# Rescheduling the second-norm pipeline (transposes, second inputs, hi/lo parts), moving the column and bound PSUM scratch to another bank, and issuing two down-projection loads earlier

A Trainium2 kernel in raw Bass, reviewed for correctness before it was run.

## The reference

~~~python
import numpy as np
import jax
import jax.numpy as jnp
def _softmax(x, axis=-1):
    return jax.nn.softmax(x, axis=axis)
def _gelu(x):
    return jax.nn.gelu(x, approximate=True)
def _silu(x):
    return jax.nn.silu(x)
def _sigmoid(x):
    return jax.nn.sigmoid(x)
def _layernorm(x, axis=-1, eps=1e-05):
    m = jnp.mean(x, axis=axis, keepdims=True)
    v = jnp.var(x, axis=axis, keepdims=True)
    return (x - m) / jnp.sqrt(v + eps)
def _scatter_add(tgt, idx, src, axis=0):
    return tgt.at[idx].add(src)
def _segment_sum(src, seg, n):
    return jax.ops.segment_sum(src, seg, n)
kernel_name = 'mk_adaln_d1_jaxref_r4_dd7f69'
def setup_inputs(seed: int=0):
    np.random.seed(seed)
    _w = jnp.asarray
    def _L0_attn_setup():
        import jax, jax.numpy as jnp
        import numpy as np
        BH = 32
        BW = 32
        key = jax.random.key(seed)
        k1, k2, k3, k4 = jax.random.split(key, 4)
        B, S, K, N = (2, 512, 1024, 1024)
        data = jax.random.normal(k1, (B, S, K), dtype=jnp.float32)
        weight = jax.random.normal(k2, (N, K), dtype=jnp.float32) * 0.02
        bias = jax.random.normal(k3, (N,), dtype=jnp.float32) * 0.02
        Nb, Kb = (N // BH, K // BW)
        block_on = jax.random.uniform(k4, (Nb, Kb)) < 0.3
        mask = jnp.repeat(jnp.repeat(block_on, BH, axis=0), BW, axis=1).astype(jnp.int32)
        return {'data': data, 'mask': mask, 'weight': weight, 'bias': bias}
    _L0_attn_in = _L0_attn_setup()
    def _L0_ffn_setup():
        import jax, jax.numpy as jnp
        import numpy as np
        D_MODEL = 1024
        D_FF = 2752
        def _dequant_matmul(x, w_int, s):
            w = w_int.astype(jnp.float32) * s
            return x @ w.T
        key = jax.random.key(seed)
        ks = jax.random.split(key, 7)
        x = jax.random.normal(ks[0], (4, 512, D_MODEL), dtype=jnp.float32)
        gate_w = jax.random.randint(ks[1], (D_FF, D_MODEL), -128, 128, dtype=jnp.int32)
        up_w = jax.random.randint(ks[2], (D_FF, D_MODEL), -128, 128, dtype=jnp.int32)
        down_w = jax.random.randint(ks[3], (D_MODEL, D_FF), -128, 128, dtype=jnp.int32)
        gate_s = jax.random.uniform(ks[4], (D_FF, 1), dtype=jnp.float32) * 0.01
        up_s = jax.random.uniform(ks[5], (D_FF, 1), dtype=jnp.float32) * 0.01
        down_s = jax.random.uniform(ks[6], (D_MODEL, 1), dtype=jnp.float32) * 0.01
        return {'x': x, 'gate_w': gate_w, 'gate_s': gate_s, 'up_w': up_w, 'up_s': up_s, 'down_w': down_w, 'down_s': down_s}
    _L0_ffn_in = _L0_ffn_setup()
    _L0_c = _w((lambda *s: np.random.randn(*s).astype(np.float32) * 0.05)(1, 1024))
    _L0_wmod = _w((lambda *s: np.random.randn(*s).astype(np.float32) * 0.05)(1024, 6 * 1024) * 1024 ** (-0.5))
    _d = {'L0_attn_data': _L0_attn_in['data'], 'L0_attn_mask': _L0_attn_in['mask'], 'L0_attn_weight': _L0_attn_in['weight'], 'L0_attn_bias': _L0_attn_in['bias'], 'L0_ffn_gate_w': _L0_ffn_in['gate_w'], 'L0_ffn_gate_s': _L0_ffn_in['gate_s'], 'L0_ffn_up_w': _L0_ffn_in['up_w'], 'L0_ffn_up_s': _L0_ffn_in['up_s'], 'L0_ffn_down_w': _L0_ffn_in['down_w'], 'L0_ffn_down_s': _L0_ffn_in['down_s'], 'L0_c': _L0_c, 'L0_wmod': _L0_wmod}
    _x0 = _d['L0_attn_data']
    _d['L0_attn_data'] = jax.random.normal(jax.random.fold_in(jax.random.key(seed), 1), (1, 2048, 1024), dtype=_x0.dtype)
    del _x0
    return _d
def reference(L0_attn_data, L0_attn_mask, L0_attn_weight, L0_attn_bias, L0_ffn_gate_w, L0_ffn_gate_s, L0_ffn_up_w, L0_ffn_up_s, L0_ffn_down_w, L0_ffn_down_s, L0_c, L0_wmod):
    def _L0_attn_ref(data, mask, weight, bias):
        import jax, jax.numpy as jnp
        import numpy as np
        BH = 32
        BW = 32
        N, K = weight.shape
        Nb, Kb = (N // BH, K // BW)
        bm = mask.reshape(Nb, BH, Kb, BW).sum(axis=(1, 3)) > 0
        wb = weight.reshape(Nb, BH, Kb, BW) * bm[:, None, :, None].astype(weight.dtype)
        w = wb.reshape(N, K)
        out = jnp.einsum('bsk,nk->bsn', data, w) + bias
        return out
    def _L0_ffn_ref(x, gate_w, gate_s, up_w, up_s, down_w, down_s):
        import jax, jax.numpy as jnp
        import numpy as np
        D_MODEL = 1024
        D_FF = 2752
        def _dequant_matmul(x, w_int, s):
            w = w_int.astype(jnp.float32) * s
            return x @ w.T
        batch, seq_len, hidden = x.shape
        x_flat = x.reshape(-1, hidden).astype(jnp.float32)
        gate = _dequant_matmul(x_flat, gate_w, gate_s)
        up = _dequant_matmul(x_flat, up_w, up_s)
        h = jax.nn.silu(gate) * up
        out = _dequant_matmul(h, down_w, down_s)
        return out.astype(x.dtype).reshape(batch, seq_len, hidden)
    x = L0_attn_data
    mod = (_silu(L0_c) @ L0_wmod).reshape(L0_c.shape[0], 6, 1, -1)
    sa, ca, ga, sb, cb, gb = (mod[:, 0], mod[:, 1], mod[:, 2], mod[:, 3], mod[:, 4], mod[:, 5])
    ga = (2 * (ga >= 0) - 1) * jnp.maximum(jnp.abs(ga), 0.25)
    gb = (2 * (gb >= 0) - 1) * jnp.maximum(jnp.abs(gb), 0.25)
    h = _layernorm(x, axis=-1) * (1 + ca) + sa
    x = x + ga * _L0_attn_ref(h, L0_attn_mask, L0_attn_weight, L0_attn_bias)
    h = _layernorm(x, axis=-1) * (1 + cb) + sb
    x = x + gb * _L0_ffn_ref(h, L0_ffn_gate_w, L0_ffn_gate_s, L0_ffn_up_w, L0_ffn_up_s, L0_ffn_down_w, L0_ffn_down_s)
    return x
_drawn_inputs = setup_inputs
def setup_inputs(seed=0):
    import zlib
    import numpy as np
    out = dict(_drawn_inputs(seed))
    spreads = {}
    factors = {'L0_attn_bias': 7.937}
    for name, (base, spread) in spreads.items():
        noise = np.random.default_rng([zlib.crc32(name.encode()), seed]).standard_normal(out[name].shape)
        drawn = base * np.exp(spread * noise) if base else spread * noise
        out[name] = jnp.asarray(drawn.astype(out[name].dtype))
    for name, factor in factors.items():
        out[name] = (out[name] * factor).astype(out[name].dtype)
    return out
~~~

## The kernel before

This version passed the check below.

Parts that the change does not touch are left out, as marked.

~~~python
from contextlib import ExitStack
import concourse.bass as bass
from concourse import mybir
F32 = mybir.dt.float32
F16 = mybir.dt.float16
I32 = mybir.dt.int32
ALU = mybir.AluOpType
ACT = mybir.ActivationFunctionType
AXX = mybir.AxisListType.X
P = 128
EPS = 1e-5
GATE_FLOOR = 0.25
def adaln_kernel(nc, data, mask, weight, bias, gate_w, gate_s, up_w, up_s, down_w, down_s, c_in, wmod, out):
    T, D = data.shape[1], data.shape[2]
    F = gate_w.shape[0]
    Q = 32
    A = P // Q
    KT = D // P
    KA = D // A
    NT = T // P
    H = 512
    FT = F // P
    FL = F - FT * P
    FA = FT * Q
    assert FL == P // 2 and FT % 2 == 1 and D == 2 * H and KA == KT * Q and NT == 16 and FT == 21
    NB = D // Q
    LO = 2048.0
    W_MAX = 128.0
    SMALL = 232
    LAST = NT - 1
    NBLK = 2
    NJ = 4
    NC = 7
    HE = NC * 2 * H
    B11, B21, T1, B22, T3, T2, T4 = range(NC)
    A11, A12, S3, A22, S1, S2, S4 = range(NC)
    NPR = FT // 2
    ORDER = [A11, S3, A12, A22, S1, S2, S4]
    W11, W21, WT3, W22, WT1, WT2, WT4 = range(NC)
    F_FROM = [0, 8, 16]
    F_SIZE = [8, 8, 5]
    x_v = data.rearrange("o (n p) d -> (o n) p d", p=P)
    out_v = out.rearrange("o (n p) d -> (o n) p d", p=P)
    x1_d = nc.dram_tensor("x1_scratch", (NT, P, D), F32).ap()
    bc_d = nc.dram_tensor("combos_scratch", (2, P, HE), F16).ap()
    h2_d = nc.dram_tensor("h2_scratch", (NBLK * NJ, P, NPR * NC * 2 * P), F16).ap()
    h2_v = h2_d.rearrange("(b j) p (i m e) -> b i p j m e", b=NBLK, i=NPR, m=NC)
    hl_d = nc.dram_tensor("h2_left_scratch", (NBLK * NJ, P, 2, 3, P), F16).ap()
    hl_v = hl_d.rearrange("(b j) p h s t -> b h p j (s t)", b=NBLK)
    wd_d = nc.dram_tensor("down_scratch", (P, NC, 4, NPR, P), F16).ap()
    wl_d = nc.dram_tensor("down_left_scratch", (P, 2, 3, H), F16).ap()
# ... lines 52 to 58 left out
    with ExitStack() as ctx:
        ctx.enter_context(nc.allow_non_contiguous_dma(reason="the scales of the weights, once, 22 KB"))
        def sem(name):
            return ctx.enter_context(nc.semaphore(name))
        small = ctx.enter_context(nc.sbuf_tensor("small", [P, SMALL], F32))
        ident = ctx.enter_context(nc.sbuf_tensor("ident", [P, P], F32))[:, :]
        WORK = nc.sbuf_bytes_remaining // 64 * 64
        work = ctx.enter_context(nc.sbuf_tensor("work", [P, WORK // 4], F32))
# ... lines 67 to 72 left out
        SLOT_B = NC * H * 2
        O_BC0 = 0
        O_WC = O_BC0 + NJ * 2 * HE
        O_STG = O_WC + 3 * SLOT_B
        O_TRN = O_STG + 2 * 4 * D
        O_GBS = O_TRN + 4 * D
        O_X = O_GBS + 4 * D
        O_STAGE = O_X + 3 * 2 * HE
# ... lines 81 to 85 left out
        PLACE = [0, 1, 3, 2]
# ... lines 87 to 95 left out
        O_XT = o
        xt = [at(o + 4 * D * k, 4 * D) for k in range(2)]
        o += 2 * 4 * D
        O_XG = o
# ... lines 100 to 107 left out
        O_HF = o
# ... lines 109 to 112 left out
        O_GA = o
# ... lines 114 to 123 left out
        O_TRNB = O_X1 + SLOT_B
        trn_b = at(O_TRNB, 4 * D, I32)
        O_KEEP = O_TRNB + 4 * D
        O_S4 = O_KEEP + 8 * H
        out_s4 = at(O_S4, 4 * H, F16).rearrange("p (j m s t) -> p m s j t", j=NJ, m=1, s=2)
        O_SLICE = O_S4 + 4 * H
# ... lines 130 to 142 left out
        SLICE_GROUP = 3
        SLICE_W = 2 * NPR * D // 2
        HB = 2 * NPR * NC * 2 * P
        QL = 4 * (NT // 2) - 1
        HQ = H // 2
        O_H2 = [0, O_X + 3 * SLICE_W]
        O_WD = {W11: HB, W21: HB + SLICE_W, WT2: O_STG, WT1: O_SLICE, WT3: O_X, W22: O_X + SLICE_W, WT4: O_X + 2 * SLICE_W}
        h2i = [at(oh, HB, F16).rearrange("p (i m s t) -> p i m s t", i=NPR, m=NC, s=2) for oh in O_H2]
        O_HL = [O_STG + SLICE_W, O_H2[1] + HB]
        hli = [at(oh, 2 * 6 * P, F16).rearrange("p (h s t) -> p h s t", h=2, s=3) for oh in O_HL]
        wd = [at(O_WD[m], SLICE_W, F16).rearrange("p (q i d) -> p i q d", q=4, i=NPR) for m in range(NC)]
        O_WL = O_WC + SLOT_B
# ... lines 155 to 160 left out
        PIECE = KT * H
# ... lines 162 to 166 left out
        o += 4 * NB * KT
        assert o + 2 * 4 * D <= O_GBS and O_X + 4 * KT * D + 2 * 4 * D + 4 * PIECE == O_R2
        mst = [b_[:, D * k:D * (k + 1)].bitcast(I32) for b_ in (late, unit16[4]) for k in range(4)]
        wst = [mid[:, D * k:D * (k + 1)] for k in range(4)] + [ga, gab] + [at(o + 4 * D * k, 4 * D) for k in range(2)]
# ... lines 171 to 185 left out
        NF = FT + 1
# ... lines 187 to 195 left out
        rstd = [[cols(1)] * 6, [cols(1) for _ in range(6)]]
        mhalf = cols(1)
        eps = cols(1)
        one = cols(1)
        two = cols(1)
        share = cols(1)
        bmx = cols(4)
        bma = cols(4)
        bdiag = cols(4)
        brow = cols(1)
        b1, g1, p1, s1, i1, b2, u2, p2, s2, i2 = (cols(1) for _ in range(10))
        pA = ctx.enter_context(nc.psum_tensor("pA", [P, 4, H], F32))
        pB = ctx.enter_context(nc.psum_tensor("pB", [P, 4, H], F32))
        z1T, z2T = pB[:, 0:2, :], pB[:, 2:4, :]
        colp = pB[:, 2, 0:2 * KT]
        colp2 = pA[:, 0, 0:2 * KT]
        boundT, boundp = pA[:, 0, P:2 * P], pA[:, 0, 3 * P:3 * P + 4]
        sump = [pB[:, 3, 4 * NB * g:4 * NB * (g + 1)] for g in range(2)]
        rowsum = [pA[:, 0, :], pA[:, 2, :], pA[:, 1, :]]
        turned = [pA[:, 1, :], pA[:, 3, :], pA[:, 0, :], pA[:, 2, :]]
        turned_low = [pA[:, 1, :], pA[:, 3, :], pB[:, 0, :], pB[:, 1, :]]
        def turned_at(u):
            return (turned if u < KT else turned_low)[u % 4]
        def move_rows(u):
            half, r = u % 2, TURNS[u // 2]
            return (wT[:, 4 * half:4 * half + 4, P * r:P * (r + 1)], turned_at(u).rearrange("p (c n) -> p c n", n=P))
        rowp = [pB[:, 2:4, :].rearrange("p h n -> p (h n)"), pB[:, 2:4, :].rearrange("p h n -> p (h n)")]
        bank = [pA[:, k, :] for k in range(4)] + [pB[:, k, :] for k in range(4)]
        run_bank, one_bank, five_bank = [bank[0], bank[3]], [bank[1], bank[4]], [bank[2], bank[5]]
        tail_bank = [bank[6], bank[7]]
        drun, done_, dfive = (bank[6], bank[7]), (bank[0], bank[1]), (bank[2], bank[3])
        consts_set = sem("consts_set")
# ... lines 228 to 240 left out
        slice_summed = sem("slice_summed")
        bounds_turned = sem("bounds_turned")
        bounds_max = sem("bounds_max")
        bma_copied = sem("bma_copied")
        m_loaded = [sem(f"m_loaded{r}") for r in range(KT)]
        w_loaded = [sem(f"w_loaded{r}") for r in range(KT)]
# ... lines 247 to 256 left out
        gb_ready = sem("gb_ready")
        bounds_in = sem("bounds_in")
        bounds_out = sem("bounds_out")
        dve_step = sem("dve_step")
# ... lines 261 to 318 left out
        SUMMED = [1, 4, 5, 6, 7, 8, 9]
        ROWS = [0, 2, 3]
        TURNS = [0, 2, 1, 3, 4, 6, 5, 7]
        SK = 3
        GROUPS = [(c, b) for b in range(2) for c in range(SK)]
        GROUPS += [(c, b) for c in range(SK, FT - SK) for b in range(2)]
        GROUPS += [(c, b) for b in range(2) for c in range(FT - SK, FT)]
        NG = len(GROUPS)
        TAIL_BEFORE = {GROUPS.index((FT - 1, 0)): 0, NG - 2: 1}
        NWC = 4
        def last_group_of(c):
            return max(k for k, (cc, _) in enumerate(GROUPS) if cc == c)
        EARLY = 2 * SK
        UNITS = [("gu", c, g) for c in range(SK) for g in range(2)]
        DOWN = [("dnl", 0, 0)] + [("dn", d + 4 * h, f) for d in range(4) for f in range(len(F_SIZE)) for h in range(2)]
        NDN = len(DOWN)
        DOWN_FROM = 13
        turned_in = {}
        FREE = {4: 4, 5: 5, 6: 6}
# ... lines 338 to 346 left out
        NUNIT = len(UNITS)
        assert NUNIT == 2 * FT + 1 + NDN
        UNIT_INC = 16 * A
# ... lines 350 to 354 left out
        def trn_of(u):
            return trn_b if u >= EARLY and u % 2 else trn_a
        dn_index = {u: n for n, u in enumerate(w for w in range(NUNIT) if UNITS[w][0] in ("dn", "dnl"))}
        TAIL_UNIT = [k[0] for k in UNITS].index("tail")
        def down_stores(n):
            return sum(0 if kind == "dn" and d < 4 else 2 if f == 2 else 1 for kind, d, f in DOWN[:n])
        OUTS = {"even": (A11, S3), "odd": (A12, A22, S1, S2, S4), "plain": (A12, A22)}
        STORES = {A11: (out_even, even_stored), A12: (out_a, a_stored), S1: (out_s12, s12_stored), S4: (out_s4, s4_stored)}
        HOME = {A11: A11, S3: A11, A12: A12, A22: A12, S1: S1, S2: S1, S4: S4}
# ... lines 364 to 368 left out
        def stores_before(g, home, blk=None):
            return sum(1 + (kind_of(i) == "plain") for i in range(g)
                       if home in OUTS[kind_of(i)] and blk in (None, GROUPS[i][1]))
        def groups_before(g, kind):
            return sum(1 for i in range(g) if kind_of(i) == kind)
        def partner(g):
            c, b = GROUPS[g]
            return GROUPS.index((c - 1, b))
        def value_of(g, m):
            b = GROUPS[g][1]
            if m in (S3, S4):
                return gate[1]
            if m == A11:
                return keep[b][0]
            if m in (S1, S2):
                return keep[b][m == S1]
            return up[m == A22]
        MID = {3: 0, 6: 1, 7: 3, 8: 5, 9: 6, **{t: t - 2 for t in range(10, NT + 1)}}
        END = {6: 2, 7: 4, 9: 7}
        SUMS_AT = {6: 1, 7: 3, 8: 5, 10: 7, **{t: t - 2 for t in range(11, LAST + 1, 2)}}
        NCONST = 13
        block = ctx.enter_context(nc.Block())
        def par(t):
            return t % 2
        def place(t):
            return t if t < 6 else t % 2
        def x1_of(t):
            return x1_late[t - 2] if 2 <= t < 6 else x1[t % 2]
        def hf_of(r):
            return hf_late if r in (2, 3) else hf
        def tb_of(r):
            return tb_late if r in (2, 3) else tb
        def wait_summed(eng, m):
            n = SUMMED.index(m) + 1
            eng.wait_ge(dve_summed, n + sum(1 for k in SUMMED[:n] if 6 <= k < 10))
        def mask_rows(eng, r, masked):
            w = wst[r].rearrange("p (b i) -> p b i", i=Q)
            bits = msum[:, NB * r:NB * (r + 1)].rearrange("p (b o) -> p b o", o=1).to_broadcast([P, NB, Q])
            eng.tensor_tensor(w, w, bits, ALU.mult).then_inc(masked, 1)
        def combos_of(t):
# ... lines 409 to 427 left out
        def store_tail(sp, blk, half):
            sp.wait_ge(tail_ready, 2 * blk + half + 1)
            sp.dma_start(hl_v[blk, half][:, :, 2 * P:3 * P], tail_out[half].rearrange("p (j t) -> p j t", j=NJ)).then_inc(tail_stored, 16)
        DOWN_ORDER = [1, 2, 6, 5, 7, 4, 3]
        def down_count(q, product):
            return NC * q + DOWN_ORDER.index(product) + 1
        RESULTS = [(0, 0), (1, 1), (1, 0), (0, 1)]
# ... lines 435 to 438 left out
        def _(sp):
# ... lines 440 to 494 left out
            sp.wait_ge(w_turned, 2 * KT)
            sp.dma_start(gab, bias.rearrange("(o n) -> o n", o=1).to_broadcast([P, D])).then_inc(bias_loaded, 16)
            load_piece(8)
            load_piece(9)
# ... lines 499 to 523 left out
            def load_h2(q):
# ... lines 525 to 528 left out
                sp.dma_start(hli[q % 2].rearrange("p h s t -> p (h s t)"),
                             hl_d[stored_pair(q)].rearrange("p h s t -> p (h s t)")).then_inc(h2_loaded[q % 2], 16)
            def load_wd(m):
                sp.dma_start(at(O_WD[m], SLICE_W, F16), wd_d[:, m].rearrange("p q i d -> p (q i d)")).then_inc(wd_loaded[m], 16)
            def load_x1(e):
                if e >= 4:
                    sp.wait_ge(res_stored[e % 4], 16 * (e // 4))
                n, h = result_at(e)
                sp.dma_start(io[e % 4], x1_d[n, :, h * H:(h + 1) * H]).then_inc(x1_loaded[e % 4], 16)
            group_of = {u: g for g, us in turned_in.items() for u in us}
            for g in range(NG + 1):
                k = g - SLICE_GROUP + 1
                if 2 <= k < KT:
                    sp.wait_ge(slice_summed, k - 1)
                    sp.dma_start(gb_slice[k % 2], mod_v[:, k, 5 * D:6 * D]).then_inc(slice_loaded[k % 2], 16)
                elif k == KT:
                    sp.wait_ge(slice_summed, KT - 1)
                    sp.dma_start(down_s_row, down_s.rearrange("n o -> o n").to_broadcast([P, D])).then_inc(down_s_loaded, 16)
                if g in TAIL_BEFORE:
                    for half in range(2):
                        store_tail(sp, TAIL_BEFORE[g], half)
                loads = [u for u in range(EARLY + 2, NUNIT) if g < NG and group_of[u - 2] == g]
                for u in loads[:1]:
                    load_unit(u)
                if g:
                    store_outs(sp, g - 1, A11 if kind_of(g - 1) == "even" else A12)
                if g and kind_of(g - 1) == "odd":
                    store_outs(sp, g - 1, S1)
                for u in loads[1:]:
                    load_unit(u)
                if g and kind_of(g - 1) == "odd":
                    store_outs(sp, g - 1, S4)
                if g == SLICE_GROUP - 1:
                    sp.wait_ge(lo_ready, NT)
                    sp.wait_ge(hi_ready, NT)
                    for k in range(2):
                        sp.dma_start(gb_slice[k % 2], mod_v[:, k, 5 * D:6 * D]).then_inc(slice_loaded[k % 2], 16)
                if g == last_of_blk[0] + 1:
                    sp.wait_ge(p3_done, last_of_blk[0] + 1)
                    sp.wait_ge(tail_done, 2)
                    sp.wait_ge(unit_cast, NUNIT)
                    wait_h2_stored(0)
                    load_h2(0)
                    sp.wait_ge(down_stored, 16 * down_stores(NDN))
                    for m in (W11, W21, WT2):
                        load_wd(m)
                if g == NG - 1:
                    sp.wait_ge(tail_ready, 4)
                    load_wd(WT1)
                    sp.dma_start(wl.rearrange("p c k d -> p (c k d)"), wl_d.rearrange("p c k d -> p (c k d)")).then_inc(wl_loaded, 16)
                    sp.wait_ge(p3_done, NG)
                    for m in (WT3, WT4, W22):
                        load_wd(m)
                    for k in range(2):
                        sp.wait_ge(x1_stored[k], 16 * (NT - 4) // 2)
                    sp.wait_ge(x1_late_stored, 16 * 4)
                    for e in range(4):
                        load_x1(e)
            wait_h2_stored(1)
            load_h2(1)
            for e in range(QL + 1):
                n, h = result_at(e)
                if e == QL:
                    for part in range(2):
                        cs = slice(HQ * part, HQ * (part + 1))
# ... lines 594 to 599 left out
                if e + 4 <= QL:
                    load_x1(e + 4)
                if e % 4 == 3 and e // 4 + 2 < NT // 2:
                    load_h2(e // 4 + 2)
            for k in range(4):
# ... lines 605 to 607 left out
        def _(pool):
            pool.memset(small[:, :], 0.0).then_inc(consts_set, 1)
            pool.memset(ident, 0.0).then_inc(consts_set, 1)
            pool.memset(blk1, 0.0).then_inc(consts_set, 1)
            pool.wait_ge(consts_set, 3)
            pool.affine_select(out=ident, in_=ident, compare_op=ALU.not_equal, fill=1.0, base=0,
                               pattern=[[-1, P]], channel_multiplier=1).then_inc(consts_set, 1)
            for a in range(A):
# ... lines 616 to 618 left out
            pool.wait_ge(consts_set, 8)
            for v, value in ((mhalf, -0.5), (eps, EPS), (one, 1.0), (two, 2.0), (share, 1.0 / P)):
                pool.memset(v, value).then_inc(consts_set, 1)
            pool.wait_ge(consts_set, NCONST)
# ... lines 623 to 709 left out
            def combine_down(u):
# ... lines 711 to 713 left out
                if kind == "dnl":
                    pool.tensor_tensor(dlast[:, D:D + H], dlast[:, 0:H], dlast[:, H:D], ALU.subtract).then_inc(down_combined, 1)
                    pool.wait_ge(down_combined, 1)
                    pool.dma_start(wl_d[:, 1].rearrange("p k d -> p (k d)"), dlast).then_inc(down_stored, 16)
                    return
                k = F_SIZE[f] // 2
                w = dcast[:, :, 0:k]
                pool.tensor_tensor(w[:, WT1], w[:, WT3], w[:, W11], ALU.subtract).then_inc(down_combined, 1)
                pool.wait_ge(down_combined, n + 1)
                pool.tensor_tensor(w[:, WT3], w[:, W22], w[:, WT3], ALU.subtract).then_inc(down_combined, 1)
                pool.tensor_tensor(w[:, WT2], w[:, W22], w[:, WT1], ALU.subtract).then_inc(down_combined, 1)
                pool.wait_ge(down_combined, n + 3)
                pool.tensor_tensor(w[:, WT4], w[:, W21], w[:, WT2], ALU.subtract).then_inc(down_combined, 1)
# ... lines 727 to 731 left out
                if f == 2:
                    pool.dma_start(wl_d[:, 0, :, P * (d - 4):P * (d - 3)], dleft).then_inc(down_stored, 16)
            def down_steps(unit):
                kind, d, f = unit
# ... lines 736 to 752 left out
        def _(act):
# ... lines 754 to 787 left out
            for u in range(KT, 2 * KT):
                move_row_half(u)
            def second_input(r):
                act.wait_ge(t_done[1], r + 1)
                if r in (4, 5):
# ... lines 793 to 795 left out
                shift_scale(hf_of(r)[par(r)].rearrange("p (c t) -> p c t", c=KT), z2T_c, 1).then_inc(hf_ready, 1)
            def hi_part(r):
                dst = combos_of(r)
                hf0, hf1 = hf_of(r)
# ... lines 800 to 815 left out
            def cast_unit(u):
                kind, c, g = UNITS[u]
                act.wait_ge(unit_turned, u + 1)
                if kind == "gu":
                    if c == NWC - 1 and g == 0:
                        for k in range(2):
                            act.wait_ge(x1_stored[k], 16 * (NT - 4) // 2)
                        act.wait_ge(z_done[1], NT)
                    if c >= NWC and g == 0:
                        act.wait_ge(p3_done, last_group_of(c - NWC) + 1)
                    dst = wc[c % NWC][:, (A11, S3)[g]:(A11, S3)[g] + 2]
                    act.activation(dst.rearrange("p m c f -> p (m c f)"), trn_of(u), ACT.Copy).then_inc(unit_cast, 1)
                elif kind == "tail":
                    act.wait_ge(p3_done, last_group_of(c - NWC) + 1)
                    act.activation(wc[c % NWC][:, 0:2].rearrange("p m c f -> p (m c f)"), trn_of(u), ACT.Copy)\
                       .then_inc(unit_cast, 1)
                elif kind == "dn":
                    act.wait_ge(down_stored, 16 * down_stores(dn_index[u]))
                    n, far = F_SIZE[g], int(c >= 4)
                    src = trn_of(u)[:, 0:n * P].rearrange("p (c d) -> p c d", d=P)
                    if n % 2:
                        act.activation(dleft[:, far], src[:, n - 1], ACT.Copy)
                    src = trn_of(u)[:, 0:n // 2 * 2 * P].rearrange("p (i o d) -> p o i d", o=2, d=P)
                    act.activation(dcast[:, 2 * far:2 * far + 2, 0:n // 2], src, ACT.Copy)\
                       .then_inc(unit_cast, 1)
                else:
                    act.wait_ge(gb_ready, 1)
                    act.activation(dlast[0:FL, 0:D], trn_of(u)[0:FL, :], ACT.Copy)
                    act.activation(dlast[FL:P, 0:D], trn_of(u)[FL:P, :], ACT.Copy, scale=1.0 / LO).then_inc(unit_cast, 1)
            evacuate(0)
            turn_out(2)
            evacuate(1)
            for t in range(2, NT + 1):
                if 11 <= t <= LAST and t != 13:
                    hi_part(t - 3)
                if t <= LAST - 1:
                    turn_out(t + 1)
                if t == 13:
                    hi_part(t - 3)
                if t == 5:
                    act.wait_ge(cols2_ready, 2)
                    second_input(0)
                    hi_part(0)
                if t in (6, 7):
                    r = 2 * t - 11
                    second_input(r)
                    second_input(r + 1)
                    hi_part(r)
                    hi_part(r + 1)
                if t == 8:
                    second_input(5)
                    hi_part(5)
                if t == 9:
                    second_input(6)
                    hi_part(6)
                    second_input(7)
                if t == 10:
                    hi_part(7)
                if 10 <= t <= LAST:
                    second_input(t - 2)
                if 9 <= t < 9 + EARLY:
                    cast_unit(t - 9)
            def take(dst, src):
                return act.activation(dst, src, ACT.Copy)
            def hi_of(g, m):
                kind = kind_of(g)
                if m in (S1, S2, S4):
                    act.wait_ge(s_ready, 3 * groups_before(g, "odd") + (S1, S2, S4).index(m) + 1)
                elif m == S3:
                    act.wait_ge(s3_ready, groups_before(g, "even") + 1)
                else:
# ... lines 887 to 889 left out
                if stores_before(g, home):
                    act.wait_ge(stored, 16 * stores_before(g, home))
                if m == S4 and g < SK:
                    act.wait_ge(lo_ready, NT)
                k = [x for x in ORDER if HOME[x] == home].index(m)
# ... lines 895 to 901 left out
            def tail_of(blk, half):
# ... lines 903 to 905 left out
                if n:
                    act.wait_ge(tail_ready, n)
                if n >= 2:
                    act.wait_ge(tail_stored, 16 * (n - 1))
# ... lines 910 to 915 left out
            act.wait_ge(xg_ready, NT)
            for g in range(NG + 1):
                k = g % 2
                outs = OUTS[kind_of(g - 1)] if g else ()
# ... lines 920 to 969 left out
        def _(pe):
            def transpose(L, t):
# ... lines 972 to 978 left out
                last.then_inc(t_done[L], 1)
            def attend(t, h, ks=range(KT)):
                if h == 0 and ks[0] == 0:
                    pe.wait_ge(hT1_ready, t + 1)
                    if t in (2, 3):
                        pe.wait_ge(evacuated, t - 1)
                    elif t >= 4:
                        pe.wait_ge(pair_free, t - 3)
                for c in ks:
                    last = pe.matmul(pA[:, 2 * par(t) + h, :], hT1[par(t)][:, c, :], wT[:, c, h * H:(h + 1) * H],
                                     start=(c == 0), stop=(c == KT - 1))
                if h == 1 and c == KT - 1:
                    last.then_inc(attn_done, 1)
            def columns(v, dst):
                if v < 2:
                    pe.wait_ge(row_copied, 2 * v + 1)
# ... lines 995 to 1029 left out
            def turn_rows(n):
# ... lines 1031 to 1035 left out
                for half in range(2):
                    u = 2 * n + half
                    if 4 <= u < KT:
                        pe.wait_ge(wT_by_dve, u - 3)
                    elif u in (10, 11):
                        pe.wait_ge(hT1_ready, 2)
                    elif u >= 12:
                        pe.wait_ge(wT_ready, u - 7)
                    for c in range(4):
                        d = 4 * half + c
                        last = pe.transpose(turned_at(u)[:, P * c:P * (c + 1)], wst[r][:, P * d:P * (d + 1)], ident)
                    last.then_inc(w_turned, 1)
            pe.wait_ge(consts_set, NCONST)
            transpose(0, 0)
            pe.wait_ge(silu_c_done, 1)
            row_sum(0)
            columns(0, colp[:, 0:KT])
            row_sum(1)
            row_sum(2, range(0, 5))
            mask_total_of(0)
            row_sum(2, range(5, KT))
            columns(1, colp[:, KT:2 * KT])
            for n in range(4):
                turn_rows(n)
            transpose(0, 1)
            pe.wait_ge(wT_by_dve, 4)
            pe.wait_ge(wT_ready, 4)
            attend(0, 0, range(0, 3))
            mask_total_of(1)
            attend(0, 0, range(3, KT))
            turn_rows(4)
            for n in range(5, KT):
                attend(1, 0, range(2 * n - 10, 2 * n - 8))
                turn_rows(n)
            attend(1, 0, range(6, KT))
            pe.wait_ge(wT_ready, 2 * KT - 4)
            attend(0, 1)
            pe.wait_ge(mask_bits, 2)
            pe.wait_ge(cols1_ready, 2)
            gate_row(2, rowp[0])
            transpose(0, 2)
            attend(1, 1)
            for t in range(2, NT + 1):
                if t == 6:
                    pe.wait_ge(bma_copied, 1)
                if t <= LAST:
                    attend(t, 0)
                if t == 5:
                    pe.wait_ge(pair_free, 3)
                    for v in (3, 4):
                        columns(v, colp2[:, KT * (v - 3):KT * (v - 2)])
                if t <= LAST - 1:
                    transpose(0, t + 1)
                if t == 3:
                    pe.wait_ge(ga_ready, 1)
                if t in MID:
                    transpose(1, MID[t])
                if t == 5:
                    attend(t, 1, range(0, 4))
                    pe.wait_ge(bounds_in, 4)
                    pe.transpose(boundT[0:4, :], bmx, ident).then_inc(bounds_turned, 1)
                    attend(t, 1, range(4, 6))
                    pe.wait_ge(bounds_max, 2)
                    pe.matmul(boundp, one[0:4].to_broadcast([4, P]), bdiag[0:4], start=True, stop=True)\
                      .then_inc(bounds_out, 1)
                    attend(t, 1, range(6, KT))
                elif t <= LAST:
                    attend(t, 1)
                if t in END:
                    transpose(1, END[t])
            def product(ps, b, w, terms, first, done):
                n = len(terms)
                for i, (m, mv_) in enumerate(terms):
                    for c in range(KT // 2):
                        for s in range(2):
                            begin = first and i == 0 and c == 0 and s == 0
                            last = pe.matmul(ps, w[:, m, c], bc[b][:, mv_, s, c], start=begin,
                                             stop=(i == n - 1 and c == KT // 2 - 1 and s == 1), skip_group_check=True)
                last.then_inc(done, 1)
            def third(g):
                c, b = GROUPS[g]
                pe.wait_ge(up2_ready, g + 1)
                product(five_bank[g % 2], b, wc[c % NWC], [(S4, B22)], False, p3_done)
            def tail(blk):
                pe.wait_ge(unit_cast, TAIL_UNIT + 1)
                w = wc[FT % NWC]
                if blk:
                    pe.wait_ge(tail_ready, 2)
                product(tail_bank[0], blk, w, [(0, B11), (1, B21)], True, tail_done)
                product(tail_bank[1], blk, w, [(0, B11), (0, T1), (1, B22)], True, tail_done)
            for g in range(NG):
                c, b = GROUPS[g]
                k, w = g % 2, wc[c % NWC]
# ... lines 1129 to 1131 left out
                if g == 0:
                    pe.wait_ge(lo_ready, 2 * NJ)
                    pe.wait_ge(hi_ready, 2 * NJ)
                    pe.wait_ge(pair_free, LAST - 2)
                if g == 1:
                    pe.wait_ge(pair_free, NT - 2)
                    pe.wait_ge(hT1_ready, NT)
                if g == SK:
# ... lines 1140 to 1142 left out
                if g >= 2:
                    pe.wait_ge(snap3_ready, g - 1)
                product(run_bank[k], b, w, [(A11, B11)], True, p1_done)
                if g:
                    third(g - 1)
# ... lines 1148 to 1154 left out
                if g == 0:
                    pe.wait_ge(pair_free, NT - 2)
                if g >= 2:
                    pe.wait_ge(gate2_ready, g - 1)
# ... lines 1159 to 1166 left out
            third(NG - 1)
            def down_product(q, banks, am, bm, first=True, left=None, last=True):
                h, hl = h2i[q % 2], hli[q % 2]
                am = ORDER.index(am)
# ... lines 1171 to 1206 left out
            NQ = NT // 2
            for q in range(NQ):
                if q == 0:
                    pe.wait_ge(tail_ready, 4)
                    for m in (W11,):
                        pe.wait_ge(wd_loaded[m], 16)
# ... lines 1213 to 1216 left out
                if q == 0:
                    pe.wait_ge(gate1_ready, NG)
                    pe.wait_ge(up1_ready, NG)
                    pe.wait_ge(wd_loaded[W21], 16)
                    pe.wait_ge(wl_loaded, 16)
                else:
                    pe.wait_ge(read_out, 4 * q - 1)
# ... lines 1224 to 1228 left out
                if q == 0:
                    pe.wait_ge(gate2_ready, NG)
                    pe.wait_ge(wd_loaded[WT1], 16)
                else:
                    pe.wait_ge(read_out, 4 * q)
# ... lines 1234 to 1253 left out
        def _(dve):
# ... lines 1255 to 1260 left out
            def stats(L, t, src):
# ... lines 1262 to 1264 left out
                dve.bn_aggr(mv[L][place(t)], bnst[L]).then_inc(mv_done[L], 1)
            def normalise(L, t):
                z, src = ((z1, xt[par(t)]), (z2, x1_of(t)))[L]
                dve.wait_ge(rstd_done[L], t + 1)
# ... lines 1269 to 1285 left out
            def residual(t):
# ... lines 1287 to 1291 left out
                ps = pA[:, 2 * par(t):2 * par(t) + 2, :].rearrange("p h n -> p (h n)")
                dve.tensor_tensor(x1_of(t), ps, ga, ALU.mult).then_inc(pair_free, 1)
                dve.wait_ge(pair_free, t - 1)
                finish(t)
            def residual_of_evacuated(t):
# ... lines 1297 to 1299 left out
            def turn_unit(u):
# ... lines 1301 to 1315 left out
                else:
                    dve.transpose(trn_of(u), s).then_inc(unit_turned, 1)
            def lo_part(r):
                dst = combos_of(r)
                hf0, hf1 = hf_of(r)
# ... lines 1321 to 1393 left out
            def bound_of(k, v):
                m = mag[:, 0:v.shape[1]]
                link(dve.scalar_tensor_tensor(out=m, in0=v, scalar=-1.0, in1=v, op0=ALU.mult, op1=ALU.max))
                dve.tensor_reduce(bmx[:, k:k + 1], m, AXX, ALU.max).then_inc(bounds_in, 1)
                dve.wait_ge(bounds_in, (k + 2) % 4 + 1)
            def cols2():
                dve.wait_ge(acc_used, 5)
                link(dve.tensor_copy(s_b, colp2[:, 0:KT]))
                dve.tensor_scalar(one_cb, colp2[:, KT:2 * KT], 1.0, None, ALU.add).then_inc(cols2_copied, 1)
                dve.wait_ge(cols2_copied, 1)
                bound_of(0, one_cb)
                bound_of(1, s_b)
            def maxima():
                dve.wait_ge(bounds_turned, 1)
                dve.tensor_reduce(brow[0:4], boundT[0:4, :], AXX, ALU.max).then_inc(bounds_max, 1)
                dve.wait_ge(bounds_max, 1)
                dve.tensor_scalar(bdiag[0:4], ident[0:4, 0:4], brow[0:4], None, ALU.mult).then_inc(bounds_max, 1)
            def scales():
                dve.wait_ge(bounds_out, 1)
                dve.tensor_copy(bma, boundp).then_inc(bma_copied, 1)
                dve.wait_ge(bma_copied, 1)
                def power(bound, p, s, inv, top):
                    link(dve.tensor_scalar(bound, bound, 2.0 ** -60, 2.0 ** 60, ALU.max, ALU.min))
# ... lines 1417 to 1446 left out
            gate_a()
            normalise(0, 3)
            residual_of_evacuated(0)
            sum_half(3, 0)
            normalise(1, 0)
            residual_of_evacuated(1)
            stats1(4)
            dve.wait_ge(scales_loaded, 16 * 2 * (A + 1))
            bound_of(2, sgs)
            bound_of(3, sus)
            sum_half(3, 1)
            normalise(0, 4)
            residual(2)
            stats1(5)
            sum_half(4, 0)
            normalise(0, 5)
            normalise(1, 1)
            residual(3)
            stats1(6)
            sum_half(4, 1)
            normalise(0, 6)
            residual(4)
            cols2()
            stats1(7)
            maxima()
            normalise(0, 7)
            scales()
            residual(5)
            for t in range(6, NT + 1):
                if t <= LAST - 2:
                    stats1(t + 2)
                if t in (6, 7, 8):
                    lo_part(2 * t - 12)
                if t == 10:
                    lo_part(6)
                    lo_part(7)
                if 11 <= t <= LAST:
                    lo_part(t - 3)
                if t <= LAST - 2:
                    normalise(0, t + 2)
                if t in MID and t > 3 and t <= LAST:
                    normalise(1, MID[t] + 1)
                if t <= LAST:
                    residual(t)
                if t in END:
                    normalise(1, END[t] + 1)
                if t in (6, 7, 8):
                    lo_part(2 * t - 11)
                if 9 <= t < 9 + EARLY:
                    turn_unit(t - 9)
            def hi_plus(dst, ps, snap):
                return dve.tensor_tensor(dst, ps, snap, ALU.add)
            def times(g, half):
                c, b = GROUPS[g]
                dst = up[half]
                if kind_of(g) == "even":
                    dst = keep[b][half]
                    earlier = [i for i in range(g) if kind_of(i) == "odd" and GROUPS[i][1] == b]
                    if earlier:
                        dve.wait_ge(h2_lo, outs_until(earlier[-1], S4))
                    elif b:
                        dve.wait_ge(t_done[1], NT)
                dve.wait_ge((silu1_ready, silu2_ready)[half], g + 1)
# ... lines 1510 to 1526 left out
            def tail_of(blk, half):
# ... lines 1528 to 1534 left out
                dve.scalar_tensor_tensor(out=tail_out[half][up_h], in0=tail_out[half][up_h], scalar=-LO, in1=ps[up_h],
                                         op0=ALU.mult, op1=ALU.add).then_inc(tail_ready, 1)
            for g in range(NG + 1):
                k = g % 2
                kind = kind_of(g - 1) if g else None
# ... lines 1540 to 1666 left out
_INS = ['L0_attn_data', 'L0_attn_mask', 'L0_attn_weight', 'L0_attn_bias', 'L0_ffn_gate_w', 'L0_ffn_gate_s',
        'L0_ffn_up_w', 'L0_ffn_up_s', 'L0_ffn_down_w', 'L0_ffn_down_s', 'L0_c', 'L0_wmod']
def kernel(**inputs):
# ... lines 1670 to 1674 left out
    for name in _INS:
        a = np.ascontiguousarray(inputs[name])
        arrays[f"in_{name}"] = a
        args.append(nc.dram_tensor(f"in_{name}", a.shape, mybir.dt.from_np(a.dtype), kind="ExternalInput").ap())
    shape = np.asarray(inputs['L0_attn_data']).shape
    out = nc.dram_tensor("out_0", shape, F32, kind="ExternalOutput").ap()
# ... lines 1681 to 1684 left out
~~~

## The change

The change removes stalls around tiles 5 to 10. The shift/scale columns and bound scratch move from bank 0 to bank 1 of `pA`, so `attend(6, 0)` can run while the bounds are being found and only `attend(6, 1)` waits for them. The second-norm transposes, `second_input`, `hi_part`, the sums and `lo_part` are respaced to two tiles per step over t = 7 to 10. The loads of `wl` and `WT1` are issued ahead of the stores at g = NG-1, because an earlier wait already covers `tail_ready`.

~~~diff
--- before.py
+++ after.py
@@ -207,10 +207,10 @@
         pA = ctx.enter_context(nc.psum_tensor("pA", [P, 4, H], F32))
         pB = ctx.enter_context(nc.psum_tensor("pB", [P, 4, H], F32))
         z1T, z2T = pB[:, 0:2, :], pB[:, 2:4, :]
         colp = pB[:, 2, 0:2 * KT]
-        colp2 = pA[:, 0, 0:2 * KT]
-        boundT, boundp = pA[:, 0, P:2 * P], pA[:, 0, 3 * P:3 * P + 4]
+        colp2 = pA[:, 1, 0:2 * KT]
+        boundT, boundp = pA[:, 1, P:2 * P], pA[:, 1, 3 * P:3 * P + 4]
         sump = [pB[:, 3, 4 * NB * g:4 * NB * (g + 1)] for g in range(2)]
         rowsum = [pA[:, 0, :], pA[:, 2, :], pA[:, 1, :]]
         turned = [pA[:, 1, :], pA[:, 3, :], pA[:, 0, :], pA[:, 2, :]]
         turned_low = [pA[:, 1, :], pA[:, 3, :], pB[:, 0, :], pB[:, 1, :]]
@@ -382,11 +382,11 @@
                 return keep[b][0]
             if m in (S1, S2):
                 return keep[b][m == S1]
             return up[m == A22]
-        MID = {3: 0, 6: 1, 7: 3, 8: 5, 9: 6, **{t: t - 2 for t in range(10, NT + 1)}}
-        END = {6: 2, 7: 4, 9: 7}
-        SUMS_AT = {6: 1, 7: 3, 8: 5, 10: 7, **{t: t - 2 for t in range(11, LAST + 1, 2)}}
+        MID = {3: 0, 7: 2, 8: 4, 9: 6, **{t: t - 2 for t in range(10, NT + 1)}}
+        END = {6: 1, 7: 3, 8: 5, 9: 7}
+        SUMS_AT = {7: 1, 8: 3, 9: 5, 10: 7, **{t: t - 2 for t in range(11, LAST + 1, 2)}}
         NCONST = 13
         block = ctx.enter_context(nc.Block())
         def par(t):
             return t % 2
@@ -546,8 +546,11 @@
                     sp.dma_start(down_s_row, down_s.rearrange("n o -> o n").to_broadcast([P, D])).then_inc(down_s_loaded, 16)
                 if g in TAIL_BEFORE:
                     for half in range(2):
                         store_tail(sp, TAIL_BEFORE[g], half)
+                if g == NG - 1:
+                    sp.dma_start(wl.rearrange("p c k d -> p (c k d)"), wl_d.rearrange("p c k d -> p (c k d)")).then_inc(wl_loaded, 16)
+                    load_wd(WT1)
                 loads = [u for u in range(EARLY + 2, NUNIT) if g < NG and group_of[u - 2] == g]
                 for u in loads[:1]:
                     load_unit(u)
                 if g:
@@ -572,11 +575,8 @@
                     sp.wait_ge(down_stored, 16 * down_stores(NDN))
                     for m in (W11, W21, WT2):
                         load_wd(m)
                 if g == NG - 1:
-                    sp.wait_ge(tail_ready, 4)
-                    load_wd(WT1)
-                    sp.dma_start(wl.rearrange("p c k d -> p (c k d)"), wl_d.rearrange("p c k d -> p (c k d)")).then_inc(wl_loaded, 16)
                     sp.wait_ge(p3_done, NG)
                     for m in (WT3, WT4, W22):
                         load_wd(m)
                     for k in range(2):
@@ -847,29 +847,22 @@
             evacuate(1)
             for t in range(2, NT + 1):
                 if 11 <= t <= LAST and t != 13:
                     hi_part(t - 3)
+                if t in (7, 8, 9, 10):
+                    second_input(2 * t - 13)
                 if t <= LAST - 1:
                     turn_out(t + 1)
                 if t == 13:
                     hi_part(t - 3)
                 if t == 5:
                     act.wait_ge(cols2_ready, 2)
                     second_input(0)
                     hi_part(0)
-                if t in (6, 7):
-                    r = 2 * t - 11
-                    second_input(r)
-                    second_input(r + 1)
-                    hi_part(r)
-                    hi_part(r + 1)
-                if t == 8:
-                    second_input(5)
-                    hi_part(5)
-                if t == 9:
-                    second_input(6)
-                    hi_part(6)
-                    second_input(7)
+                if t in (7, 8, 9):
+                    second_input(2 * t - 12)
+                    hi_part(2 * t - 13)
+                    hi_part(2 * t - 12)
                 if t == 10:
                     hi_part(7)
                 if 10 <= t <= LAST:
                     second_input(t - 2)
@@ -1076,32 +1069,32 @@
             transpose(0, 2)
             attend(1, 1)
             for t in range(2, NT + 1):
                 if t == 6:
-                    pe.wait_ge(bma_copied, 1)
-                if t <= LAST:
+                    attend(t, 0, range(0, 4))
+                    pe.wait_ge(bounds_in, 4)
+                    pe.transpose(boundT[0:4, :], bmx, ident).then_inc(bounds_turned, 1)
+                    attend(t, 0, range(4, 6))
+                    pe.wait_ge(bounds_max, 2)
+                    pe.matmul(boundp, one[0:4].to_broadcast([4, P]), bdiag[0:4], start=True, stop=True)\
+                      .then_inc(bounds_out, 1)
+                    attend(t, 0, range(6, KT))
+                elif t <= LAST:
                     attend(t, 0)
-                if t == 5:
-                    pe.wait_ge(pair_free, 3)
-                    for v in (3, 4):
-                        columns(v, colp2[:, KT * (v - 3):KT * (v - 2)])
                 if t <= LAST - 1:
                     transpose(0, t + 1)
                 if t == 3:
                     pe.wait_ge(ga_ready, 1)
                 if t in MID:
                     transpose(1, MID[t])
+                if t == 6:
+                    pe.wait_ge(bma_copied, 1)
+                if t <= LAST:
+                    attend(t, 1)
                 if t == 5:
-                    attend(t, 1, range(0, 4))
-                    pe.wait_ge(bounds_in, 4)
-                    pe.transpose(boundT[0:4, :], bmx, ident).then_inc(bounds_turned, 1)
-                    attend(t, 1, range(4, 6))
-                    pe.wait_ge(bounds_max, 2)
-                    pe.matmul(boundp, one[0:4].to_broadcast([4, P]), bdiag[0:4], start=True, stop=True)\
-                      .then_inc(bounds_out, 1)
-                    attend(t, 1, range(6, KT))
-                elif t <= LAST:
-                    attend(t, 1)
+                    pe.wait_ge(pair_free, 3)
+                    for v in (3, 4):
+                        columns(v, colp2[:, KT * (v - 3):KT * (v - 2)])
                 if t in END:
                     transpose(1, END[t])
             def product(ps, b, w, terms, first, done):
                 n = len(terms)
@@ -1462,10 +1455,10 @@
             normalise(0, 5)
             normalise(1, 1)
             residual(3)
             stats1(6)
+            normalise(0, 6)
             sum_half(4, 1)
-            normalise(0, 6)
             residual(4)
             cols2()
             stats1(7)
             maxima()
@@ -1474,25 +1467,27 @@
             residual(5)
             for t in range(6, NT + 1):
                 if t <= LAST - 2:
                     stats1(t + 2)
-                if t in (6, 7, 8):
-                    lo_part(2 * t - 12)
+                if t == 7:
+                    lo_part(0)
+                if t in (8, 9, 10):
+                    lo_part(2 * t - 15)
+                    lo_part(2 * t - 14)
                 if t == 10:
-                    lo_part(6)
                     lo_part(7)
                 if 11 <= t <= LAST:
                     lo_part(t - 3)
                 if t <= LAST - 2:
                     normalise(0, t + 2)
                 if t in MID and t > 3 and t <= LAST:
                     normalise(1, MID[t] + 1)
+                if t == 8:
+                    normalise(1, END[t] + 1)
                 if t <= LAST:
                     residual(t)
-                if t in END:
+                if t in END and t != 8:
                     normalise(1, END[t] + 1)
-                if t in (6, 7, 8):
-                    lo_part(2 * t - 11)
                 if 9 <= t < 9 + EARLY:
                     turn_unit(t - 9)
             def hi_plus(dst, ps, snap):
                 return dve.tensor_tensor(dst, ps, snap, ALU.add)
~~~

## The check

The check is the build for the chip, then a run in the instruction-level simulator with its race detector on. The run must end, and the outputs must be finite and agree with the reference within bounds. The ways it can end:

A. it passes
B. a data race: two accesses to the same memory (SBUF, PSUM or DRAM) that nothing orders, a PSUM bank conflict among them
C. a semaphore race: a wait that different increments can meet, or an increment or clear that is not ordered with a wait and can change what the wait sees
D. deadlock or hang: instructions wait on each other for ever, whether the build finds the cycle, the simulator stops, or the run times out
E. NaN or inf turns up in an output or on the way
F. wrong values: finite, but they differ from the reference by more than the check allows
G. a read of memory that was never written or still holds another tile's data, or an access out of bounds
H. the build refuses the kernel: no space, an operand or instruction that the hardware rules do not allow, or a check of the builder such as low-precision accumulation
I. the chip stops the program with an error

## The review, before the run

**PSUM move to bank 1: safe.** `residual(4)` is the last reader of banks 0 and 1. PE waits `pair_free, 3` before `columns(3)` and `columns(4)`.
- DVE copies `colp2` before `bound_of(0)` and `bound_of(1)`, and PE waits `bounds_in, 4` before it writes `boundT`.
- `bounds_max, 2` orders the read of `boundT` before the `boundp` matmul. `bma_copied` stands before `attend(6, 1)`, the next writer of bank 1.
- The split `attend(6, 0)` accumulates in bank 0 only. The Trainium skill's PSUM page makes bank × quadrant the unit of collision, so DVE reads of bank 1 do not meet it.

**Bounds cycle: none.** `cols2` needs the columns after `attend(5, 1)` and `transpose(0, 6)`. `normalise(0, 6)` and `sum_half(4, 1)` both precede `residual(4)`. ACT runs `turn_out(6)` before it waits for `cols2_ready`.

**SP loads: safe as far as shown.** `store_tail` at g = NG-2 already waits `tail_ready` ≥ 4. `down_stored` and `unit_cast` were fully waited at NG-3. `wl` takes 6144 of the 7168 bytes of `wc[1]`, whose last PE reader is the tail.

**z2, x1 and mv: safe.** New transposes of L=1 are 0 at t=3, 1 at t=6, then (2,3), (4,5), (6,7) at t=7, 8, 9, then one per step. Every number appears once and in order.
- `normalise(1, 6)` still precedes `residual(8)`, which reuses `x1[0]` and `mv[1][0]`. `normalise(1, 7)` precedes `residual(9)`.
- `lo_part` runs 0 | 1,2 | 3,4 | 5,6,7 with no gaps.

**hf: least trusted.** `hf_of` gives separate buffers only to r = 2 and 3, so r = 4 and r = 6 both write `hf[0]`, and r = 5 writes `hf[1]`. The sums named by `SUMS_AT` are for odd r. They appear in none of the visible ACT, DVE or PE loops, so they almost certainly run on Pool. The differences T1, T2 and T4 of a tile pair need both tiles, so the sum for r = 5 must read `hf[0]` as written by r = 4.

Formerly ACT ran `second_input(5)` and `hi_part(5)` at t=8, then `second_input(6)` at t=9. `hi_part(5)` consumes the sums, so ACT's program order held back the overwrite of `hf[0]` until Pool had finished.

The new order at t=9 is `second_input(5)`, `turn_out(10)`, `second_input(6)`, `hi_part(5)`, `hi_part(6)`. The overwrite now comes before the instruction that waited for Pool, while `SUMS_AT` puts sum 5 at t=9, in the same window. The earlier pairs escape: r = 2 goes to `hf_late`, and r = 4 follows `hi_part(1)` from t=7. Only (5, 6) share a buffer set.

The remaining guard is the hidden wait after `if r in (4, 5):`, which has room for about one wait per case.
- If r = 6 waits for `lo_ready` ≥ 5, `lo_part(4)` at DVE t=9 satisfies it. Nothing then orders the ACT write of `hf[0]` after Pool's read. `t_done[1]` ≥ 7 only needs `transpose(1, 6)`, hence `second_input(5)`, which is also what releases Pool. `turn_out(10)` depends on earlier work only. That is a race.
- If it waits for the whole pair, `lo_ready` ≥ 6, then `lo_part(5)` at DVE t=10 needs `hi_part(5)`, which ACT has placed behind the waiting instruction. PE then stalls at `transpose(1, 7)` and the kernel hangs.

One wait on `lo_ready` cannot cover both `lo_part(4)` and sum 5 without also needing `hi_part(5)`. The new `lo_part` placement, 3 and 4 at t=9, fits an author relying on the per-tile wait, so the race is likelier than the hang.

**Other steps.** At t=10, `second_input(7)` needs `lo_part(5)`, which needs `hi_part(5)` from t=9. `hi_part(7)`, then `lo_part(7)`, follows as before. Numerics, shapes and dtypes do not change.

A 21%, B 44%, C 2%, D 26%, E 1%, F 3%, G 1%, H 1%, I 1%.

Forecast: B.

## The result

The version deadlocked.

~~~text
DeadlockException: Deadlock detected!
simulate(): machine quiescent with 36 timeline(s) still parked — deadlock:
  core 0 I-1058: parked on SemWait { wait: SyncWait { sync_type: semaphore, id: 162, ant_name: Some("mv_done0"), wait_mode: sem_ge_imm, wait_value: Some(13), wait_reg: None }, receive_overhead_ns: 35 }
  core 0 I-1060: parked on DeviceAcquire { device: Engine { engine: Pool, component: WAIT_STAGE }, role: OTHER, parts: DeviceParts { mask: 65535, mode: 0 } }
  core 0 I-1063: parked on DeviceAcquire { device: Engine { engine: Pool, component: WAIT_STAGE }, role: OTHER, parts: DeviceParts { mask: 65535, mode: 0 } }
  core 0 I-146: parked on SemWait { wait: SyncWait { sync_type: semaphore, id: 189, ant_name: Some("unit_turned"), wait_mode: sem_ge_imm, wait_value: Some(1), wait_reg: None }, receive_overhead_ns: 0 }
  core 0 I-1815: parked on SemWait { wait: SyncWait { sync_type: semaphore, id: 184, ant_name: Some("lo_ready"), wait_mode: sem_ge_imm, wait_value: Some(6), wait_reg: None }, receive_overhead_ns: 8 }
  core 0 I-1816: parked on DeviceAcquire { device: Engine { engine: Activation, component: WAIT_STAGE }, role: OTHER, parts: DeviceParts { mask: 65535, mode: 0 } }
  core 0 I-1817: parked on DeviceAcquire { device: Engine { engine: Activation, component: WAIT_STAGE }, role: OTHER, parts: DeviceParts { mask: 65535, mode: 0 } }
  core 0 I-1818: parked on DeviceAcquire { device: Engine { engine: Activation, component: WAIT_STAGE }, role: OTHER, parts: DeviceParts { mask: 65535, mode: 0 } }
  core 0 I-1819: parked on DeviceAcquire { device: Engine { engine: Activation, component: WAIT_STAGE }, role: OTHER, parts: DeviceParts { mask: 65535, mode: 0 } }
  core 0 I-1820: parked on DeviceAcquire { device: Engine { engine: Activation, component: WAIT_STAGE }, role: OTHER, parts: DeviceParts { mask: 65535, mode: 0 } }
  core 0 I-1821: parked on DeviceAcquire { device: Engine { engine: Activation, component: WAIT_STAGE }, role: OTHER, parts: DeviceParts { mask: 65535, mode: 0 } }
  core 0 I-1822: parked on DeviceAcquire { device: Engine { engine: Activation, component: WAIT_STAGE }, role: OTHER, parts: DeviceParts { mask: 65535, mode: 0 } }
  core 0 I-1824: parked on DeviceAcquire { device: Engine { engine: Activation, component: WAIT_STAGE }, role: OTHER, parts: DeviceParts { mask: 65535, mode: 0 } }
  core 0 I-1830: parked on DeviceAcquire { device: Engine { engine: Activation, component: ISSUE_QUEUE }, role: OTHER, parts: DeviceParts { mask: 65535, mode: 0 } 
~~~

## The repair

A later version passed the same check. Against the failing version:

~~~diff
--- before.py
+++ after.py
@@ -852,22 +852,26 @@
                     second_input(2 * t - 13)
                 if t <= LAST - 1:
                     turn_out(t + 1)
                 if t == 13:
                     hi_part(t - 3)
                 if t == 5:
                     act.wait_ge(cols2_ready, 2)
                     second_input(0)
                     hi_part(0)
-                if t in (7, 8, 9):
+                if t in (7, 8):
                     second_input(2 * t - 12)
                     hi_part(2 * t - 13)
                     hi_part(2 * t - 12)
+                if t == 9:
+                    hi_part(5)
+                    second_input(6)
+                    hi_part(6)
                 if t == 10:
                     hi_part(7)
                 if 10 <= t <= LAST:
                     second_input(t - 2)
                 if 9 <= t < 9 + EARLY:
                     cast_unit(t - 9)
             def take(dst, src):
                 return act.activation(dst, src, ACT.Copy)
             def hi_of(g, m):
@@ -1464,33 +1468,36 @@
             maxima()
             normalise(0, 7)
             scales()
             residual(5)
             for t in range(6, NT + 1):
                 if t <= LAST - 2:
                     stats1(t + 2)
                 if t == 7:
                     lo_part(0)
-                if t in (8, 9, 10):
+                if t in (8, 9):
                     lo_part(2 * t - 15)
                     lo_part(2 * t - 14)
                 if t == 10:
+                    lo_part(6)
                     lo_part(7)
                 if 11 <= t <= LAST:
                     lo_part(t - 3)
                 if t <= LAST - 2:
                     normalise(0, t + 2)
                 if t in MID and t > 3 and t <= LAST:
                     normalise(1, MID[t] + 1)
                 if t == 8:
                     normalise(1, END[t] + 1)
                 if t <= LAST:
                     residual(t)
+                if t == 9:
+                    lo_part(5)
                 if t in END and t != 8:
                     normalise(1, END[t] + 1)
                 if 9 <= t < 9 + EARLY:
                     turn_unit(t - 9)
             def hi_plus(dst, ps, snap):
                 return dve.tensor_tensor(dst, ps, snap, ALU.add)
             def times(g, half):
                 c, b = GROUPS[g]
                 dst = up[half]
~~~

## Which parts matter

Each of these was run through the same check:

- the repair without its part at lines 1473 to 1473 (from `if t in (8, 9, 10):`) of the failing version: failed with a data race ("RaceCondition: Single-core race (core 0) / READ(work) without proper synchronization with prior op WRITE(work) which is Activation instruction #179, but this READ is only synchronized with Activation instructions through #176. / Prior Instruction I-1833 : ACT Activation wait:S[lo_ready]>=6 out=[dt.float32@work_set+47360:[[52848, 128], [1, 128]]] in=[dt.float32@pB_set+1024:[[2048, 128], [1, 128]], dt.float32@small_set+32:[[232, 128], [1, 1]], dt.float32@small_set+40:[[232, 128], [1, 1]], 0] func=ActivationFunctionType.Identity ")
- only the part of the repair at lines 861 to 861 (from `if t in (7, 8, 9):`) of the failing version: deadlocked, as before
- only the part of the repair at lines 865 to 865 (from `if t == 10:`) of the failing version: deadlocked, as before
- only the part of the repair at lines 1473 to 1473 (from `if t in (8, 9, 10):`) of the failing version: deadlocked, as before
- only the part of the repair at lines 1477 to 1477 (from `lo_part(7)`) of the failing version: deadlocked, as before
- only the part of the repair at lines 1488 to 1488 (from `if t in END and t != 8:`) of the failing version: deadlocked, as before

## Why

The fault is the new trip t = 9, on ScalarE and VectorE together.

**The wait.** The head ACT instruction is parked on `lo_ready` with `wait_value: Some(6)`. The waits `pe.wait_ge(lo_ready, 2 * NJ)` and `act.wait_ge(lo_ready, NT)` fit one increment per tile. The sixth then comes from `lo_part(5)`.

**The waiter.**
- `unit_turned` has not reached 1, so VectorE has not finished `turn_unit(0)` at the end of trip 9, and ACT has not passed `cast_unit(0)`.
- `mv_done0` has not reached 13. By the calls shown, that increment is `stats1(12)`, at VectorE trip 10.
- A wait for 6 anywhere on ACT up to and including `hi_part(5)` would also hang the repaired version.
- That leaves `second_input(6)` or `hi_part(6)`. The race message of the partial run shows an ACT Identity that reads `pB_set+1024` (the start of `z2T`) under `S[lo_ready]>=6`, which is the shape of a `second_input`.

**Code order at trip 9.**
- ACT: `second_input(5)`, `turn_out(10)`, `second_input(6)`, `hi_part(5)`, `hi_part(6)`, `cast_unit(0)`.
- VectorE: `stats1(11)`, `lo_part(3)`, `lo_part(4)`, `normalise(0, 11)`, `normalise(1, 7)`, `residual(9)`, `normalise(1, 8)`, `turn_unit(0)`. Trip 10 follows: `stats1(12)`, `lo_part(5)` and the rest.
- PE: `attend(9, 0)`, `transpose(0, 10)`, `transpose(1, 6)`, `attend(9, 1)`, `transpose(1, 7)`.

**Two cycles close.**
1. `lo_part(5)` needs `hi_part(5)`, which stands behind `second_input(6)` on ACT. `second_input(6)` waits for `lo_part(5)`.
2. `lo_part(5)` stands behind `normalise(1, 8)` on VectorE. `normalise(1, 8)` needs `transpose(1, 7)` to have read z2, and `transpose(1, 7)` needs `second_input(6)` to have emptied `z2T`.

The bodies that hold these waits are partly left out, so both chains are inferred. VectorE stopping before `stats1(12)` fits a stall at `normalise(1, 8)`. The version before ran `hi_part(5)` on ACT and `lo_part(5)` on VectorE in trip 8, ahead of `second_input(6)` in trip 9.

**What the repair does.**
- Lines 861 and 865 put `hi_part(5)` before `second_input(6)`. This cuts cycle 1.
- Line 1488 adds `lo_part(5)` to trip 9, ahead of `normalise(1, 8)`. This cuts cycle 2.
- Lines 1473 and 1477 drop `lo_part(5)` and `lo_part(6)` from the trip-10 pair and put `lo_part(6)` back, so each tile is done once.

The wait stays in place, so the order is cured and the check is not silenced.

**What the part runs decide.**
- Line 1488 alone still deadlocked, although `lo_part(5)` then precedes `normalise(1, 8)`. That fits cycle 1 being enough by itself.
- The other single-part runs say little. Line 861 alone drops `hi_part(5)`, `second_input(6)` and `hi_part(6)`. Line 865 alone leaves the stuck call ahead of the new block. Line 1473 alone removes `lo_part(5)` and `lo_part(6)`. Line 1477 alone sits beyond the stall.
- Without line 1473, `lo_part(5)` and `lo_part(6)` each run twice. The race fits a repeated `lo_part` reading a buffer that ACT refills once `lo_ready` reaches 6. That line is needed for correctness, not to break the cycle.

Lines 861 and 865 together without the VectorE change were not run, so cycle 2 alone is not shown by any run. The PSUM bank move, the split of `attend(6, 0)`, the early SP loads and the new `MID`, `END` and `SUMS_AT` tables all remain in the version that passed, so none of them is the cause by itself.

## On a chip

It would hang a chip too: ScalarE would wait for a `lo_ready` increment that VectorE can issue only after ScalarE moves on. This rests on the code's order, on the chains inferred above and on the Trainium skill's TensorE page, which gives ScalarE and VectorE strict FIFO queues. The skill's page on debugging hangs lists an unsatisfiable set of semaphore waits as a cause of kernel hangs; no chip run is shown.

## The review in hindsight

The review named the place, trip 9 with `second_input(6)` moved ahead of `hi_part(5)`. It also wrote out the result: "If it waits for the whole pair, `lo_ready` ≥ 6, then `lo_part(5)` at DVE t=10 needs `hi_part(5)`, which ACT has placed behind the waiting instruction." It then chose B.

The step that went wrong was "fits an author relying on the per-tile wait, so the race is likelier than the hang". That guessed at the author's reliance instead of deriving the wait. The line holding it is left out, but the passing version constrains it.

Both `hi_part` and `lo_part` open with `hf0, hf1 = hf_of(r)`, which suggests that `lo_part(5)` reads `hf[0]`, the buffer `second_input(6)` overwrites. In the old VectorE order `lo_part(5)` came last in trip 8, after `normalise(1, 6)`, `normalise(0, 10)` and `residual(8)`. So neither `t_done[1]` ≥ 7 nor `turn_out(10)` implied that it had finished. A version clean under the race detector therefore very likely had a direct wait for the sixth `lo_ready`. The review credited ACT's program order after `hi_part(5)`, which would protect the read by the sums, wherever they run, but not `lo_part(5)`.

It also missed the second cycle through `normalise(1, 8)`.

## What to carry to other kernels

When instructions are moved across loop trips, write each engine's new order side by side and follow every cross-engine wait to its producer. If the increment that the wait needs depends on anything behind the waiter on the same in-order queue, the kernel hangs.
Where a wait's value cannot be seen, infer what it must order from the version that passed the race detector: find the last reader of the reused buffer and see what else could have ordered it.
When a step that two engines take part in moves on one of them, check whether it has to move on the other too, and that each tile is still done exactly once. Here the earlier `lo_part(5)` on VectorE alone still deadlocked, and the run with doubled calls gave a data race.
